# A change to a kernel

A Trainium2 kernel in raw Bass. Each change is traced through the code before it is run; then its result is given, and at the end why.

## The inputs

From the reference program:

~~~python
kernel_name = 'mk_xattn_ffn_d1_seqx_r8_0f091e'
~~~

The reference program's inputs, by name, type and shape:

~~~text
x: float32 [2, 512, 128]
ctx_1024: float32 [2, 77, 128]
mask_Bx1xSxS2_ik1: int32 [2, 1, 512, 77]
L0_xattn_Wv: float32 [8, 8]
L0_xattn_Wk: float32 [8, 8]
L0_xattn_Wq: float32 [8, 8]
L0_xattn_Wo: float32 [128, 128]
L0_xattn_bo: float32 [128]
L0_ffn_router_w: float32 [8, 128]
L0_ffn_w_fc: float32 [8, 512, 128]
L0_ffn_w_proj: float32 [8, 128, 512]
L0_ffn_shared_fc: float32 [512, 128]
L0_ffn_shared_proj: float32 [128, 512]
~~~

## The kernel

This version passes the check below. Parts that the changes do not touch are left out, as marked.

~~~python
from contextlib import ExitStack
import concourse.bass as bass
from concourse import mybir
F32 = mybir.dt.float32
F32R = mybir.dt.float32r
BF16 = mybir.dt.bfloat16
I32 = mybir.dt.int32
ALU = mybir.AluOpType
ACT = mybir.ActivationFunctionType
AX_X = mybir.AxisListType.X
P = 128
B, S, D = 2, 512, 128
NT = B * S // P
TB = S // P
H, HD = 16, 8
SK = 77
SKP = 80
UH = H // 2
JH = 4
NU = NT * 2
UPB = TB * 2
CH = UH * SKP // P
NE = 8
NN = NE + 1
FF = 512
# ... lines 26 to 32 stand in the diff
SMALL = 3 * HD
def xattn_moe(nc, x, ctx_t, mask, small, wo_r, bo, w_all, out):
    ctx = ExitStack()
    with ctx:
        def sb(name, shape, dt):
            return ctx.enter_context(nc.sbuf_tensor(name, shape, dt))
        def sem(name):
            return ctx.enter_context(nc.semaphore(name))
# ... lines 41 to 44 left out
        small_sb = sb("small_sb", [P, SMALL], F32)
        wo_sb = sb("wo_sb", [P, D + NE], F32)
        bo_sb = sb("bo_sb", [P, D], F32)
        ident = sb("ident", [P, P], F32)
        ident_bf = sb("ident_bf", [P, P], BF16)
        head_mask = sb("head_mask", [P, H], F32)
        group_mask = sb("group_mask", [P, JH], F32)
        minus_half = sb("minus_half", [P, TB], F32)
# ... lines 53 to 55 left out
        mv = sb("mv", [P, 2, NT, 2], F32)
        var_eps = sb("var_eps", [P, 2, NT], F32)
        rstd = sb("rstd", [P, 2, NT], F32)
        xn = sb("xn", [P, NT, D], F32)
        xn_hi = sb("xn_hi", [P, B, S], F32R)
        xn_lo = sb("xn_lo", [P, B, S], F32R)
        bd = sb("bd", [P, 3, H, HD], F32)
# ... lines 63 to 67 left out
        vblk_t = sb("vblk_t", [P, B, H, SKP], F32)
        vblk = sb("vblk", [P, B * 2 * CH, P], F32)
        mask_bias = sb("mask_bias", [P, NT, SK], BF16)
        s_max = sb("s_max", [P, 2, UH], F32)
        s_sum = sb("s_sum", [P, 2, UH], F32)
# ... lines 73 to 79 stand in the diff
        x2 = sb("x2", [P, NT, D], F32)
        xn2 = sb("xn2", [P, NT, D], F32)
        xn2_t = sb("xn2_t", [P, B, S], F32)
        x2_hi = sb("x2_hi", [P, B, S], F32R)
        x2_lo = sb("x2_lo", [P, B, S], F32R)
# ... lines 85 to 90 left out
        comb = sb("comb", [P, B, TB, NE], F32)
        root = sb("root", [P, B, TB, NE], F32)
        root_t = sb("root_t", [TB * NE, B, P], F32)
        w_raw = sb("w_raw", [P, 2, 2 * FF], F32)
        w_hi = sb("w_hi", [P, 2, 2 * FF], F32R)
        w_lo = sb("w_lo", [P, 2, 2 * FF], F32R)
        root_b = sb("root_b", [P, 2, B, S], F32)
        xs = sb("xs", [P, B, S], F32)
# ... lines 99 to 105 stand in the diff
        y_out = sb("y_out", [P, NT, D], F32)
        ps = ctx.enter_context(nc.psum_tensor("ps", [P, 8, 512], F32))
        PROB_BANK = (4, 5)
        Y_BANK = (4, 5)
        PV_BANK, MISC_BANK = 6, 7
        x_in = [sem("x_in0"), sem("x_in1")]
        ctx_in, mask_in, small_in, wo_in, bo_in = (sem(n) for n in (
            "ctx_in", "mask_in", "small_in", "wo_in", "bo_in"))
        w_in = [sem("w_in0"), sem("w_in1")]
        root_in = [[sem(f"root_in{q}{h}") for h in range(B)] for q in range(2)]
# ... lines 116 to 123 stand in the diff
        kv_done, kv_read, kq_done, kblk_ready = (sem(n) for n in (
            "kv_done", "kv_read", "kq_done", "kblk_ready"))
        vt_done, vblk_ready = sem("vt_done"), sem("vblk_ready")
        score_done, max_done, sub_done, exp_done, sum_done, rec_done, norm_done = (sem(n) for n in (
            "score_done", "max_done", "sub_done", "exp_done", "sum_done", "rec_done", "norm_done"))
        pt_done, pt_read, pv_half, attn_read, proj_o = (sem(n) for n in (
            "pt_done", "pt_read", "pv_half", "attn_read", "proj_o"))
        x2_done, xt2_done, xn2_read, x2_hi_done, x2_lo_done = (sem(n) for n in (
            "x2_done", "xt2_done", "xn2_read", "x2_hi_done", "x2_lo_done"))
        logit_done, logit_read, rexp_done, comb_done, root_done, root_t_done, root_t_read = (
            sem(n) for n in ("logit_done", "logit_read", "rexp_done", "comb_done", "root_done",
                             "root_t_done", "root_t_read"))
        w_hi_done, w_lo_done = sem("w_hi_done"), sem("w_lo_done")
        xs_done, xs_hi_done, xs_lo_done = sem("xs_done"), sem("xs_hi_done"), sem("xs_lo_done")
        up_done, relu_done, square_done, hid_hi_done, hid_lo_done, down_done = (sem(n) for n in (
            "up_done", "relu_done", "square_done", "hid_hi_done", "hid_lo_done", "down_done"))
        y_read, y_t_done, y_ready = sem("y_read"), sem("y_t_done"), sem("y_ready")
        def at_least(eng, s, n):
            if not isinstance(n, int) or n > 0:
                eng.wait_ge(s, n)
        def heads_of(bank):
            return ps[:, bank, 0:JH * SK].rearrange("p (j k) -> p j k", k=SK)
        def slot_of(n):
            return (n + 1) % 2
        block = ctx.enter_context(nc.Block())
        @block.sync
        def _(sp):
# ... lines 151 to 153 left out
            sp.dma_start(x_sb[:, TB:NT, :], x_v[:, TB:NT, :]).then_inc(x_in[1], 16)
            sp.dma_start(wo_sb[:, :], wo_r).then_inc(wo_in, 16)
            sp.dma_start(bo_sb[:, :], bo.partition_broadcast(P)).then_inc(bo_in, 16)
            for n in range(2):
                sp.dma_start(w_raw[:, slot_of(n), :], w_all[n, :, :]).then_inc(w_in[slot_of(n)], 16)
            def load_w(n, slot):
                at_least(sp, w_lo_done, n - 1)
                sp.dma_start(w_raw[:, slot, :], w_all[n, :, :]).then_inc(w_in[slot], 16)
            def load_root(n, slot, h):
                at_least(sp, xs_done, 2 * (n - 1) + h - 3)
                sp.dma_start(root_b[:, slot, h, :],
                             root_dram[n - 1, h * S:(h + 1) * S].partition_broadcast(P))\
                  .then_inc(root_in[slot][h], 16)
            load_w(2, 1)
            for h in range(B):
                sp.wait_ge(root_t_read, h + 1)
                sp.dma_start(root_dram.rearrange("e (b t p) -> b t e p", b=B, t=TB)[h, :, :, :],
                             root_t[:, h, :]).then_inc(root_out[h], 16)
# ... lines 172 to 185 left out
        def _(pool):
            steps = [0]
            def link(ins):
# ... lines 189 to 215 stand in the diff
            root_inverse(1, 0, 1)
            for i in range(NE):
                last = pool.memset(prio[:, i:i + 1], float(NE - i))
            last.then_inc(const_ready, 1)
            pool.memset(vblk_t[:, :, :, SK:SKP], 0.0).then_inc(const_ready, 1)
# ... lines 221 to 228 stand in the diff
                pool.wait_ge(kv_read, 2)
                pool.tensor_tensor(vblk_t[:, b, :, 0:SK], v_t[:, b, :].unsqueeze(1).broadcast_to([P, H, SK]),
                                   head_mask[:, :].unsqueeze(2).broadcast_to([P, H, SK]),
                                   ALU.mult).then_inc(vblk_t_ready, 1)
            def split_lo(n, slot):
                pool.wait_ge(w_hi_done, n + 1)
                pool.tensor_tensor(w_lo[:, slot, :], w_raw[:, slot, :], w_hi[:, slot, :].bitcast(F32),
                                   ALU.subtract).then_inc(w_lo_done, 1)
            for k in range(NU):
# ... lines 238 to 240 left out
                if k == 4:
                    pool.wait_ge(bo_in, 16)
                    pool.wait_ge(x_in[0], 16)
                    pool.wait_ge(x_in[1], 16)
                    pool.tensor_tensor(x_bo[:, :, :], x_sb[:, :, :],
                                       bo_sb[:, :].unsqueeze(1).broadcast_to([P, NT, D]), ALU.add)\
# ... lines 247 to 253 stand in the diff
            pool.tensor_tensor(root[:, 0, :, :].rearrange("p t e -> p (t e)"),
                               comb[:, 0, :, :].rearrange("p t e -> p (t e)"),
                               plus_half[:, :], ALU.pow).then_inc(root_done, 1)
            root_inverse(3, 1, 1)
            def scale_x(n, slot, turn, h):
                m = 2 * (n - 1) + h
                pool.wait_ge(root_in[slot][h], 16 * turn)
# ... lines 261 to 275 stand in the diff
                          bass.AP(tensor=small.tensor, offset=0, ap=[[0, H], [SMALL, HD], [1, SMALL]]))\
                .then_inc(small_in, 16)
            act.dma_start(ctx_sb[:, :], ctx_t).then_inc(ctx_in, 16)
            act.wait_ge(kv_done, 1)
# ... lines 280 to 289 stand in the diff
                act.activation(prob[:, k % 2, :, :], s_sub[:, k % 2, :, :], ACT.Exp, scale=SCALE)\
                    .then_inc(exp_done, 1)
            def read_transposed(k):
                b, half, qt = k // UPB, k % UPB // TB, k % TB
                if b > 0:
                    act.wait_ge(pv_half, half + 1)
                at = 0
                for i, cnt in enumerate((3, CH - 3)):
                    act.wait_ge(pt_done, 2 * k + i + 1)
                    act.activation(prob_t[:, half, at:at + cnt, qt * P:(qt + 1) * P],
                                   ps[:, PROB_BANK[i], 0:cnt * P].rearrange("p (c q) -> p c q", q=P),
                                   ACT.Copy).then_inc(pt_read, 1)
                    at += cnt
            def read_attn(b):
                act.wait_ge(pv_half, 2 * b + 2)
                if b > 0:
# ... lines 306 to 312 stand in the diff
                act.activation(w_hi[:, slot, :], w_raw[:, slot, :], ACT.Copy).then_inc(w_hi_done, 1)
# ... lines 314 to 339 stand in the diff
                at_least(act, square_done, i - 1)
                act.activation(hid_r[:, f % 2, :], ps[:, f, :], ACT.Relu).then_inc(relu_done, 1)
# ... lines 342 to 371 stand in the diff
        @block.vector
        def _(dve):
            steps = [0]
            def link(ins):
                steps[0] += 1
                ins.then_inc(dve_step, 1)
                dve.wait_ge(dve_step, steps[0])
            def layer_norm_stats(which, src, g):
                for t in range(g * TB, (g + 1) * TB):
                    last = dve.bn_stats(stats[:, which, t, :], src[:, t, :])
                link(last)
                for t in range(g * TB, (g + 1) * TB):
                    last = dve.bn_aggr(mv[:, which, t, :], stats[:, which, t, :])
                link(last)
                dve.tensor_scalar(var_eps[:, which, g * TB:(g + 1) * TB], mv[:, which, g * TB:(g + 1) * TB, 1],
                                  EPS, None, ALU.add).then_inc(var_ready, 1)
# ... lines 388 to 403 stand in the diff
            dve.wait_ge(kq_done, 1)
            link(dve.tensor_tensor(
                kblk[:, :, :, :],
                ps[:, PROB_BANK[1], 0:B * SK].rearrange("p (b k) -> p b k", k=SK).unsqueeze(2)
                .broadcast_to([P, B, JH, SK]),
                group_mask[:, :].unsqueeze(1).unsqueeze(3).broadcast_to([P, B, JH, SK]), ALU.mult))
# ... lines 410 to 416 stand in the diff
                                  ps[:, 2 * (k % 2):2 * (k % 2) + 2, 0:JH * SK]
                                  .rearrange("p g (j k) -> p g j k", k=SK), AX_X, ALU.max)\
                    .then_inc(max_done, 1)
            def scores_sub(k):
                dve.wait_ge(max_done, k + 1)
                at_least(dve, exp_done, k - 1)
                dve.tensor_tensor(s_sub[:, k % 2, :, :].rearrange("p (g j) k -> p g j k", j=JH),
# ... lines 424 to 426 left out
                                  .broadcast_to([P, 2, JH, SK]), ALU.subtract).then_inc(sub_done, 1)
            def probs_sum(k):
                dve.wait_ge(exp_done, k + 1)
                dve.tensor_reduce(s_sum[:, k % 2, :], prob[:, k % 2, :, :], AX_X, ALU.add).then_inc(sum_done, 1)
# ... lines 431 to 434 left out
            def residual(b):
                dve.wait_ge(proj_o, b + 1)
                dve.wait_ge(xbo_ready, 1)
                dve.tensor_tensor(x2[:, b * TB:(b + 1) * TB, :],
                                  ps[:, MISC_BANK, :].rearrange("p (t d) -> p t d", d=D),
                                  x_bo[:, b * TB:(b + 1) * TB, :], ALU.add).then_inc(x2_done, 1)
                dve.wait_ge(x2_done, b + 1)
            def split_x2(b):
                dve.wait_ge(xn2_read, b + 1)
                dve.tensor_copy(x2_hi[:, b, :], xn2_t[:, b, :]).then_inc(x2_hi_done, 1)
                dve.wait_ge(x2_hi_done, b + 1)
                dve.tensor_tensor(x2_lo[:, b, :], xn2_t[:, b, :], x2_hi[:, b, :].bitcast(F32), ALU.subtract)\
                    .then_inc(x2_lo_done, 1)
            for k in range(NU + 1):
# ... lines 449 to 456 left out
                if k == 0:
                    dve.wait_ge(x_in[1], 16)
                    layer_norm_stats(0, x_sb, 1)
# ... lines 460 to 475 stand in the diff
                    .then_inc(logit_read, 1)
            def over_experts(a):
                return a.unsqueeze(2).broadcast_to([P, TB, NE])
            def router_top2(b):
# ... lines 480 to 493 left out
                link(dve.tensor_reduce(r_s[:, 5, :], r_a[:, :, :], AX_X, ALU.max))
                link(dve.tensor_tensor(r_a[:, :, :], r_a[:, :, :], over_experts(r_s[:, 5, :]), ALU.is_equal))
                link(dve.tensor_tensor(r_s[:, 6, :], r_s[:, 2, :], r_s[:, 4, :], ALU.add))
                link(dve.tensor_scalar(r_s[:, 6, :], r_s[:, 6, :], 1e-9, None, ALU.max))
                link(dve.reciprocal(r_s[:, 7, :], r_s[:, 6, :]))
# ... lines 499 to 514 stand in the diff
                dve.wait_ge(xs_done, m + 1)
                if not isinstance(n, int) or n > 1:
                    dve.wait_ge(up_done, FT * (2 * n + h - 1))
                dve.tensor_copy(xs_hi[:, h, :], xs[:, h, :]).then_inc(xs_hi_done, 1)
                dve.wait_ge(xs_hi_done, m + 1)
                dve.tensor_tensor(xs_lo[:, h, :], xs[:, h, :], xs_hi[:, h, :].bitcast(F32), ALU.subtract)\
                    .then_inc(xs_lo_done, 1)
            def split_w(n, slot, wturn):
# ... lines 523 to 551 stand in the diff
                                  ps[:, (PV_BANK, MISC_BANK)[h], :].rearrange("p (t d) -> p t d", d=D),
                                  x2[:, h * TB:(h + 1) * TB, :], ALU.add).then_inc(y_ready, 1)
        @block.tensor
        def _(pe):
# ... lines 556 to 559 left out
            pe.wait_ge(bd_ready, 3)
            pe.wait_ge(ctx_in, 16)
            def bd_of(i):
                return bd[:, i, :, :].rearrange("p h e -> p (h e)")
            pe.matmul(ps[:, PROB_BANK[0], 0:B * SK], lhsT=bd_of(0), rhs=ctx_sb[:, :], start=True, stop=True)
            pe.matmul(ps[:, PROB_BANK[0], 256:256 + B * SK], lhsT=bd_of(2), rhs=ctx_sb[:, :],
                      start=True, stop=True).then_inc(kv_done, 1)
            pe.wait_ge(kv_read, 1)
# ... lines 568 to 585 stand in the diff
                    r0, r1 = 32 * g, 32 * g + 32
                    dst = heads_of(2 * (k % 2) + i)
                    q = slice(qt * P, (qt + 1) * P)
                    pe.matmul(dst, lhsT=ident_bf[:, :],
                              rhs=mask_bias[:, b * TB + qt, :].unsqueeze(1).broadcast_to([P, JH, SK]),
                              start=True, stop=False)
                    last = three(dst, xn_hi[r0:r1, b, q], xn_lo[r0:r1, b, q],
                                 kblk_hi[r0:r1, b, :, :], kblk_lo[r0:r1, b, :, :], False, True)
                last.then_inc(score_done, 1)
            def transpose_probs(k):
# ... lines 596 to 602 stand in the diff
                                       rows[:, c * P:(c + 1) * P], ident[:, :])
                    if c in (2, CH - 1):
                        ins.then_inc(pt_done, 1)
            def pv(b, c):
                half = c // CH
                if c % CH == 0:
                    pe.wait_ge(pt_read, 2 * (UPB * b + TB * (half + 1)))
                    pe.wait_ge(vblk_ready, 5)
                    if b > 0 and c == 0:
                        pe.wait_ge(attn_read, b)
                ins = pe.matmul(ps[:, PV_BANK, :], lhsT=vblk[:, b * 2 * CH + c, :],
                                rhs=prob_t[:, half, c % CH, :], start=(c == 0), stop=(c == 2 * CH - 1))
                if c % CH == CH - 1:
                    ins.then_inc(pv_half, 1)
            def project_out(b):
                pe.wait_ge(attn_read, b + 1)
                if b == 0:
# ... lines 620 to 633 stand in the diff
                    transpose_x(1, xn, 1, PV_BANK, xt_done)
# ... lines 635 to 641 stand in the diff
                    at_least(pe, vblk_ready, r)
                    pe.wait_ge(const_ready, 2)
                    flat = vblk_t[:, :, :, :].rearrange("p b h k -> p (b h k)")
                    for j in range(4):
                        c = 4 * r + j
# ... lines 647 to 672 stand in the diff
                pe.wait_ge(root_done, b + 1)
                if b == 0:
                    pe.wait_ge(xn2_read, 2)
                else:
                    pe.wait_ge(root_t_read, b)
                pe.transpose(ps[0:TB * NE, MISC_BANK, 0:P], root[:, b, :, :].rearrange("p t e -> p (t e)"),
                             ident[:, :]).then_inc(root_t_done, 1)
# ... lines 680 to 685 stand in the diff
                if f == 0:
                    if first:
                        pe.wait_ge(x2_lo_done, h + 1)
                    else:
                        pe.wait_ge(xs_lo_done, 2 * (n - 1) + h + 1)
                hi, lo = (x2_hi, x2_lo) if first else (xs_hi, xs_lo)
                w = slice(f * P, (f + 1) * P)
                three(ps[:, f, :], w_hi[:, slot, w], w_lo[:, slot, w], hi[:, h, :], lo[:, h, :], True, True)\
# ... lines 694 to 730 stand in the diff
                bank = (PV_BANK, MISC_BANK)[h]
                for t in range(TB):
                    last = pe.transpose(ps[:, bank, t * P:(t + 1) * P], y_t[:, h, t * P:(t + 1) * P], ident[:, :])
                last.then_inc(y_t_done, 1)
def kernel(x, ctx_1024, mask_Bx1xSxS2_ik1, L0_xattn_Wv, L0_xattn_Wk, L0_xattn_Wq, L0_xattn_Wo, L0_xattn_bo,
# ... lines 736 to 739 left out
    up = np.concatenate([np.asarray(L0_ffn_shared_fc)[None], np.asarray(L0_ffn_w_fc)]).transpose(0, 2, 1)
    down = np.concatenate([np.asarray(L0_ffn_shared_proj)[None], np.asarray(L0_ffn_w_proj)])
    down = down.reshape(NN, D, FT, P).transpose(0, 3, 2, 1).reshape(NN, P, FF)
# ... lines 743 to 761 left out
~~~

## The check

Each version is built for the chip and then run in the instruction-level simulator with its race detector on. The run must end, and the outputs must be finite and agree with the reference within bounds. A version can fail by a data race, a semaphore race, a deadlock, NaN or inf, wrong values, a read of memory that it has not written, or a refusal by the build. The simulator fills memory that was never written with NaN and refuses most reads of bytes that still belong to an earlier tile. The race detector takes semaphore waits and drains, with what follows from them, as order. Queue order serves between TensorE's matmuls and transposes, except in the row-tile case below; on another engine it does not order a compute instruction's write after an earlier compute instruction's read, whatever the distance. It also counts as data races, when nothing orders them, two engines on one PSUM bank and 32-partition quadrant, reads included; two matmuls from different row tiles of one tiling mode into one bank and quadrant; and two Pool instructions in which different Q7 cores both read or both write the same 16 partitions, the cores being counted from each operand's start partition. A wait on an engine's compute instruction covers its earlier compute instructions. Most reads of SBUF or PSUM bytes last written under another tensor's name are refused, padding included.

## Change 1, to the kernel above

~~~diff
--- before.py
+++ after.py
@@ -26,7 +26,9 @@
 FT = FF // P
 BPN = B * FT
 NB = NN * BPN
-LAG = 2
+LAG = FT
+TLAG = 3
+PNR = 4
 EPS = 1e-5
 MASKED = -1e20
 SCALE = 1.0 / float(D) ** 0.5
@@ -73,7 +75,7 @@
         s_rec = sb("s_rec", [P, 2, UH], F32)
         s_sub = sb("s_sub", [P, 2, UH, SK], F32)
         prob = sb("prob", [P, 2, UH, SK], F32)
-        prob_n = sb("prob_n", [P, 2, UH, SKP], F32)
+        prob_n = sb("prob_n", [P, PNR, UH, SKP], F32)
         prob_t = sb("prob_t", [P, 2, CH, S], F32)
         attn_t = sb("attn_t", [P, S], F32)
         x_bo = sb("x_bo", [P, NT, D], F32)
@@ -99,7 +101,7 @@
         xs_hi = sb("xs_hi", [P, B, S], F32R)
         xs_lo = sb("xs_lo", [P, B, S], F32R)
         hid_r = sb("hid_r", [P, 2, S], F32)
-        hid = sb("hid", [P, 2, S], F32)
+        hid = sb("hid", [P, FT, S], F32)
         hid_hi = sb("hid_hi", [P, FT, S], F32R)
         hid_lo = sb("hid_lo", [P, FT, S], F32R)
         y_t = sb("y_t", [P, B, S], F32)
@@ -116,8 +118,8 @@
         root_out = [sem("root_out0"), sem("root_out1")]
         out_done = sem("out_done")
         pool_step, dve_step = sem("pool_step"), sem("dve_step")
-        ident_ready, const_ready, bd_ready, group_ready = (sem(n) for n in (
-            "ident_ready", "const_ready", "bd_ready", "group_ready"))
+        ident_ready, const_ready, bd_ready, head_ready = (sem(n) for n in (
+            "ident_ready", "const_ready", "bd_ready", "head_ready"))
         bias_ready, xbo_ready, vblk_t_ready = sem("bias_ready"), sem("xbo_ready"), sem("vblk_t_ready")
         var_ready, rstd_ready, xn_ready = sem("var_ready"), sem("rstd_ready"), sem("xn_ready")
         xt_done, xn_hi_done, xn_lo_done = sem("xt_done"), sem("xn_hi_done"), sem("xn_lo_done")
@@ -189,27 +191,22 @@
                 steps[0] += 1
                 ins.then_inc(pool_step, 1)
                 pool.wait_ge(pool_step, steps[0])
-            link(pool.memset(ident[:, :], 0.0))
-            link(pool.affine_select(out=ident[:, :], in_=ident[:, :], compare_op=ALU.not_equal, fill=1.0,
-                                    base=0, pattern=[[-1, P]], channel_multiplier=1))
-            pool.tensor_copy(ident_bf[:, :], ident[:, :]).then_inc(ident_ready, 1)
-            link(pool.memset(minus_half[:, :], -0.5))
             link(pool.memset(head_mask[:, :], 1.0))
             link(pool.affine_select(out=head_mask[:, :], in_=head_mask[:, :], compare_op=ALU.is_ge, fill=0.0,
                                     base=0, pattern=[[-HD, H]], channel_multiplier=1))
-            link(pool.affine_select(out=head_mask[:, :], in_=head_mask[:, :], compare_op=ALU.is_ge, fill=0.0,
-                                    base=HD - 1, pattern=[[HD, H]], channel_multiplier=-1))
-            pool.wait_ge(small_in, 16)
-            for i in range(3):
-                pool.tensor_tensor(bd[:, i, :, :],
-                                   small_sb[:, i * HD:(i + 1) * HD].unsqueeze(1).broadcast_to([P, H, HD]),
-                                   head_mask[:, :].unsqueeze(2).broadcast_to([P, H, HD]),
-                                   ALU.mult).then_inc(bd_ready, 1)
+            pool.affine_select(out=head_mask[:, :], in_=head_mask[:, :], compare_op=ALU.is_ge, fill=0.0,
+                               base=HD - 1, pattern=[[HD, H]], channel_multiplier=-1).then_inc(head_ready, 1)
+            link(pool.memset(ident[:, :], 0.0))
+            pool.affine_select(out=ident[:, :], in_=ident[:, :], compare_op=ALU.not_equal, fill=1.0,
+                               base=0, pattern=[[-1, P]], channel_multiplier=1).then_inc(ident_ready, 1)
+            link(pool.memset(minus_half[:, :], -0.5))
             def root_inverse(i, which, g):
                 pool.wait_ge(var_ready, i + 1)
                 pool.tensor_tensor(rstd[:, which, g * TB:(g + 1) * TB], var_eps[:, which, g * TB:(g + 1) * TB],
                                    minus_half[:, :], ALU.pow).then_inc(rstd_ready, 1)
             root_inverse(0, 0, 0)
+            pool.wait_ge(ident_ready, 1)
+            pool.tensor_copy(ident_bf[:, :], ident[:, :]).then_inc(ident_ready, 1)
             pool.wait_ge(mask_in, 16)
             pool.tensor_scalar(mask_bias[:, :, :], mask_sb[:, :, :], 0.0, MASKED, ALU.is_equal, ALU.mult)\
                 .then_inc(bias_ready, 1)
@@ -221,8 +218,8 @@
             pool.memset(prob_n[:, :, :, SK:SKP], 0.0).then_inc(const_ready, 1)
             def normalise(k):
                 pool.wait_ge(rec_done, k + 1)
-                at_least(pool, pt_done, 2 * (k - 1))
-                pool.tensor_tensor(prob_n[:, k % 2, :, 0:SK], prob[:, k % 2, :, :],
+                at_least(pool, pt_done, 2 * (k - PNR + 1))
+                pool.tensor_tensor(prob_n[:, k % PNR, :, 0:SK], prob[:, k % 2, :, :],
                                    s_rec[:, k % 2, :].unsqueeze(2).broadcast_to([P, UH, SK]),
                                    ALU.mult).then_inc(norm_done, 1)
             def v_blocks(b):
@@ -247,7 +244,7 @@
                         .then_inc(xbo_ready, 1)
                 if k in (8, 10):
                     split_lo((k - 8) // 2, slot_of((k - 8) // 2))
-                if k == 13:
+                if k == 14:
                     root_inverse(2, 1, 0)
             pool.wait_ge(comb_done, 1)
             link(pool.memset(plus_half[:, :], 0.5))
@@ -261,15 +258,12 @@
                 at_least(pool, xs_lo_done, m - 1)
                 pool.tensor_tensor(xs[:, h, :], xn2_t[:, h, :], root_b[:, slot, h, :], ALU.mult)\
                     .then_inc(xs_done, 1)
-            def network(n, slot, turn):
-                if not isinstance(n, int) or n > 0:
-                    scale_x(n, slot, turn, 1)
-                    if not isinstance(n, int) or n < NN - 1:
-                        split_lo(n + 1, 1 - slot)
-                if not isinstance(n, int) or n < NN - 1:
-                    scale_x(n + 1, 1 - slot, turn + (1 - (1 - slot)), 0)
-            for n in range(NN):
-                network(n, slot_of(n), (n + 1) // 2)
+            scale_x(1, 0, 1, 0)
+            scale_x(1, 0, 1, 1)
+            for n in range(1, NN - 1):
+                for h in range(B):
+                    scale_x(n + 1, slot_of(n + 1), (n + 2) // 2, h)
+                split_lo(n + 1, slot_of(n + 1))
         @block.scalar
         def _(act):
             act.dma_start(small_sb[:, :],
@@ -280,10 +274,10 @@
             act.activation(k_t[:, :], ps[:, PROB_BANK[0], 0:B * SK], ACT.Copy).then_inc(kv_read, 1)
             act.activation(v_t[:, :, :].rearrange("p b k -> p (b k)"),
                            ps[:, PROB_BANK[0], 256:256 + B * SK], ACT.Copy).then_inc(kv_read, 1)
-            def xn_high(b, bank):
-                act.wait_ge(xt_done, b + 1)
-                act.activation(xn_hi[:, b, :], ps[:, bank, :], ACT.Copy).then_inc(xn_hi_done, 1)
-            xn_high(0, MISC_BANK)
+            for t in range(TB):
+                act.wait_ge(xt_done, t + 1)
+                act.activation(xn_hi[:, 0, t * P:(t + 1) * P], ps[:, MISC_BANK, t * P:(t + 1) * P], ACT.Copy)\
+                    .then_inc(xn_hi_done, 1)
             def exps(k):
                 act.wait_ge(sub_done, k + 1)
                 at_least(act, norm_done, k - 1)
@@ -306,7 +300,7 @@
                     act.wait_ge(proj_o, b)
                 act.activation(attn_t[:, :], ps[:, PV_BANK, :], ACT.Copy).then_inc(attn_read, 1)
             def read_xn2(b):
-                act.wait_ge(xt2_done, b + 1)
+                act.wait_ge(xt2_done, TB * (b + 1))
                 act.activation(xn2_t[:, b, :], ps[:, MISC_BANK, :], ACT.Copy).then_inc(xn2_read, 1)
             def split_hi(n, slot):
                 act.wait_ge(w_in[slot], 16)
@@ -314,26 +308,26 @@
             def router_exp(b):
                 act.wait_ge(logit_read, b + 1)
                 act.activation(r_exp[:, b, :, :], r_exp[:, b, :, :], ACT.Exp).then_inc(rexp_done, 1)
-            for k in range(NU + 2):
+            for k in range(NU + TLAG):
+                if k == 14:
+                    read_attn(0)
                 if k < NU:
                     exps(k)
                 if k == 3:
-                    xn_high(1, PV_BANK)
+                    act.wait_ge(xt_done, NT)
+                    act.activation(xn_hi[:, 1, :], ps[:, PV_BANK, :], ACT.Copy).then_inc(xn_hi_done, 1)
                 if 3 <= k < 8:
                     r = k - 3
                     act.wait_ge(vt_done, r + 1)
                     act.activation(vblk[:, 4 * r:4 * r + 4, :],
                                    ps[:, MISC_BANK, :].rearrange("p (c q) -> p c q", q=P), ACT.Copy)\
                         .then_inc(vblk_ready, 1)
-                if k >= 2:
-                    read_transposed(k - 2)
+                if k >= TLAG:
+                    read_transposed(k - TLAG)
                 if k in (8, 9):
                     split_hi(k - 8, slot_of(k - 8))
-                if k == 13:
-                    read_attn(0)
-            read_xn2(0)
-            read_attn(1)
-            router_exp(0)
+                if k == 17:
+                    read_xn2(0)
             def relu(n, h, f):
                 i = BPN * n + FT * h + f
                 act.wait_ge(up_done, i + 1)
@@ -342,30 +336,47 @@
             def square(n, h, f):
                 i = BPN * n + FT * h + f
                 act.wait_ge(relu_done, i + 1)
-                at_least(act, hid_lo_done, i - 1)
-                act.activation(hid[:, f % 2, :], hid_r[:, f % 2, :], ACT.Square).then_inc(square_done, 1)
-            def network(n):
+                at_least(act, hid_lo_done, i - 3)
+                act.activation(hid[:, f, :], hid_r[:, f % 2, :], ACT.Square).then_inc(square_done, 1)
+            def read_root(b):
+                act.wait_ge(root_t_done, b + 1)
+                act.activation(root_t[:, b, :], ps[0:TB * NE, MISC_BANK, 0:P], ACT.Copy).then_inc(root_t_read, 1)
+            relu(0, 0, 0)
+            router_exp(0)
+            relu(0, 0, 1)
+            square(0, 0, 0)
+            square(0, 0, 1)
+            read_attn(1)
+            relu(0, 0, 2)
+            square(0, 0, 2)
+            relu(0, 0, 3)
+            square(0, 0, 3)
+            read_xn2(1)
+            relu(0, 1, 0)
+            router_exp(1)
+            relu(0, 1, 1)
+            square(0, 1, 0)
+            read_root(0)
+            relu(0, 1, 2)
+            square(0, 1, 1)
+            relu(0, 1, 3)
+            square(0, 1, 2)
+            for n in range(1, NN):
                 for h in range(B):
                     for f in range(FT):
                         relu(n, h, f)
-                        square(n, h, f)
-                        extra(n, h, f)
-            def extra(n, h, f):
-                if (n, h, f) == (0, 0, 2):
-                    read_xn2(1)
-                if (n, h, f) == (0, 1, 0):
-                    router_exp(1)
-                if (n, h, f) == (0, 1, 1):
-                    act.wait_ge(root_t_done, 1)
-                    act.activation(root_t[:, 0, :], ps[0:TB * NE, MISC_BANK, 0:P], ACT.Copy).then_inc(root_t_read, 1)
-                if (n, h, f) == (1, 0, 1):
-                    act.wait_ge(comb_done, 2)
-                    act.activation(root[:, 1, :, :], comb[:, 1, :, :], ACT.Sqrt).then_inc(root_done, 1)
-                if (n, h, f) == (1, 0, 2):
-                    act.wait_ge(root_t_done, 2)
-                    act.activation(root_t[:, 1, :], ps[0:TB * NE, MISC_BANK, 0:P], ACT.Copy).then_inc(root_t_read, 1)
-            for n in range(NN):
-                network(n)
+                        if f > 0:
+                            square(n, h, f - 1)
+                        elif h > 0:
+                            square(n, h - 1, FT - 1)
+                        else:
+                            square(n - 1, B - 1, FT - 1)
+                        if (n, h, f) == (1, 0, 1):
+                            act.wait_ge(comb_done, 2)
+                            act.activation(root[:, 1, :, :], comb[:, 1, :, :], ACT.Sqrt).then_inc(root_done, 1)
+                        if (n, h, f) == (1, 0, 2):
+                            read_root(1)
+            square(NN - 1, B - 1, FT - 1)
             for h in range(B):
                 act.wait_ge(down_done, NB if h else NB - FT)
                 act.activation(y_t[:, h, :], ps[:, Y_BANK[h], :], ACT.Copy).then_inc(y_read, 1)
@@ -388,16 +399,17 @@
             def layer_norm_apply(i, which, src, dst, g):
                 dve.wait_ge(rstd_ready, i + 1)
                 for t in range(g * TB, (g + 1) * TB):
-                    last = dve.tensor_scalar(dst[:, t, :], src[:, t, :], mv[:, which, t, 0:1],
-                                             rstd[:, which, t:t + 1], ALU.subtract, ALU.mult)
-                last.then_inc(xn_ready, 1)
-            def xn_low(b, bank):
-                dve.wait_ge(xn_hi_done, b + 1)
-                dve.tensor_tensor(xn_lo[:, b, :], ps[:, bank, :], xn_hi[:, b, :].bitcast(F32),
-                                  ALU.subtract).then_inc(xn_lo_done, 1)
+                    dve.tensor_scalar(dst[:, t, :], src[:, t, :], mv[:, which, t, 0:1],
+                                      rstd[:, which, t:t + 1], ALU.subtract, ALU.mult).then_inc(xn_ready, 1)
+            dve.wait_ge(head_ready, 1)
+            dve.wait_ge(small_in, 16)
+            for i in range(3):
+                dve.tensor_tensor(bd[:, i, :, :],
+                                  small_sb[:, i * HD:(i + 1) * HD].unsqueeze(1).broadcast_to([P, H, HD]),
+                                  head_mask[:, :].unsqueeze(2).broadcast_to([P, H, HD]),
+                                  ALU.mult).then_inc(bd_ready, 1)
             dve.wait_ge(x_in[0], 16)
             layer_norm_stats(0, x_sb, 0)
-            dve.wait_ge(bd_ready, 1)
             link(dve.tensor_reduce(group_mask[:, :], head_mask[:, :].rearrange("p (g j) -> p j g", j=JH),
                                    AX_X, ALU.add))
             layer_norm_apply(0, 0, x_sb, xn, 0)
@@ -410,7 +422,10 @@
             link(dve.tensor_copy(kblk_hi[:, :, :, :], kblk[:, :, :, :]))
             dve.tensor_tensor(kblk_lo[:, :, :, :], kblk[:, :, :, :], kblk_hi[:, :, :, :].bitcast(F32),
                               ALU.subtract).then_inc(kblk_ready, 1)
-            xn_low(0, MISC_BANK)
+            for t in range(TB):
+                dve.wait_ge(xn_hi_done, t + 1)
+                dve.tensor_tensor(xn_lo[:, 0, t * P:(t + 1) * P], ps[:, MISC_BANK, t * P:(t + 1) * P],
+                                  xn_hi[:, 0, t * P:(t + 1) * P].bitcast(F32), ALU.subtract).then_inc(xn_lo_done, 1)
             def scores_max(k):
                 dve.wait_ge(score_done, k + 1)
                 dve.tensor_reduce(s_max[:, k % 2, :].rearrange("p (g j) -> p g j", j=JH),
@@ -460,16 +475,18 @@
                 if k == 1:
                     layer_norm_apply(1, 0, x_sb, xn, 1)
                 if k == 4:
-                    xn_low(1, PV_BANK)
-                if k == 13:
+                    dve.wait_ge(xn_hi_done, TB + 1)
+                    dve.tensor_tensor(xn_lo[:, 1, :], ps[:, PV_BANK, :], xn_hi[:, 1, :].bitcast(F32),
+                                      ALU.subtract).then_inc(xn_lo_done, 1)
+                if k == 15:
                     residual(0)
                     layer_norm_stats(1, x2, 0)
-                if k == 14:
+                if k == 16:
                     layer_norm_apply(2, 1, x2, xn2, 0)
             split_x2(0)
             def router_sub(b):
                 dve.wait_ge(logit_done, b + 1)
-                logits = ps[:, PV_BANK, 0:TB * NE].rearrange("p (t e) -> p t e", e=NE)
+                logits = ps[:, (MISC_BANK, PV_BANK)[b], 0:TB * NE].rearrange("p (t e) -> p t e", e=NE)
                 link(dve.tensor_reduce(r_s[:, 0, :], logits, AX_X, ALU.max))
                 dve.tensor_tensor(r_exp[:, b, :, :], logits,
                                   r_s[:, 0, :].unsqueeze(2).broadcast_to([P, TB, NE]), ALU.subtract)\
@@ -499,16 +516,15 @@
                 link(dve.tensor_tensor(r_a[:, :, :], r_a[:, :, :], r_b[:, :, :], ALU.add))
                 link(dve.tensor_tensor(r_c[:, :, :], r_p[:, :, :], over_experts(r_s[:, 7, :]), ALU.mult))
                 dve.tensor_tensor(comb[:, b, :, :], r_c[:, :, :], r_a[:, :, :], ALU.mult).then_inc(comb_done, 1)
-            dve.wait_ge(const_ready, 1)
-            router_sub(0)
-            router_top2(0)
-            def split_hid(n, h, f):
+            def hid_high(n, h, f):
                 i = BPN * n + FT * h + f
                 dve.wait_ge(square_done, i + 1)
                 at_least(dve, down_done, i - 3)
-                dve.tensor_copy(hid_hi[:, f, :], hid[:, f % 2, :]).then_inc(hid_hi_done, 1)
+                dve.tensor_copy(hid_hi[:, f, :], hid[:, f, :]).then_inc(hid_hi_done, 1)
+            def hid_low(n, h, f):
+                i = BPN * n + FT * h + f
                 dve.wait_ge(hid_hi_done, i + 1)
-                dve.tensor_tensor(hid_lo[:, f, :], hid[:, f % 2, :], hid_hi[:, f, :].bitcast(F32),
+                dve.tensor_tensor(hid_lo[:, f, :], hid[:, f, :], hid_hi[:, f, :].bitcast(F32),
                                   ALU.subtract).then_inc(hid_lo_done, 1)
             def split_xs(n, h):
                 m = 2 * (n - 1) + h
@@ -523,29 +539,49 @@
                 dve.wait_ge(w_in[slot], 16 * wturn)
                 dve.wait_ge(down_done, BPN * (n - 1))
                 dve.tensor_copy(w_hi[:, slot, :], w_raw[:, slot, :]).then_inc(w_hi_done, 1)
-            def network(n, slot, wturn):
+            dve.wait_ge(const_ready, 1)
+            router_sub(0)
+            router_top2(0)
+            hid_high(0, 0, 0)
+            hid_high(0, 0, 1)
+            hid_low(0, 0, 0)
+            hid_low(0, 0, 1)
+            residual(1)
+            layer_norm_stats(1, x2, 1)
+            hid_high(0, 0, 2)
+            layer_norm_apply(3, 1, x2, xn2, 1)
+            hid_low(0, 0, 2)
+            hid_high(0, 0, 3)
+            hid_low(0, 0, 3)
+            split_x2(1)
+            router_sub(1)
+            hid_high(0, 1, 0)
+            router_top2(1)
+            hid_high(0, 1, 1)
+            hid_low(0, 1, 0)
+            split_xs(1, 0)
+            hid_high(0, 1, 2)
+            hid_low(0, 1, 1)
+            hid_high(0, 1, 3)
+            hid_low(0, 1, 2)
+            for n in range(1, NN):
+                slot = slot_of(n)
                 for h in range(B):
                     for f in range(FT):
-                        split_hid(n, h, f)
-                        if (n, h, f) == (0, 0, 0):
-                            residual(1)
-                            layer_norm_stats(1, x2, 1)
-                        if (n, h, f) == (0, 0, 1):
-                            layer_norm_apply(3, 1, x2, xn2, 1)
-                        if (n, h, f) == (0, 0, 2):
-                            split_x2(1)
-                        if (n, h, f) == (0, 0, 3):
-                            router_sub(1)
-                        if (n, h, f) == (0, 1, 0):
-                            router_top2(1)
-                        if h == 0 and f == 2 and n > 0:
+                        hid_high(n, h, f)
+                        if f > 0:
+                            hid_low(n, h, f - 1)
+                        elif h > 0:
+                            hid_low(n, h - 1, FT - 1)
+                        else:
+                            hid_low(n - 1, B - 1, FT - 1)
+                        if h == 0 and f == 1:
                             split_xs(n, 1)
-                        if h == 0 and f == 3 and 0 < n < NN - 1:
-                            split_w(n + 1, 1 - slot, wturn)
-                        if h == 1 and f == 2 and n < NN - 1:
+                        if h == 0 and f == 3 and n < NN - 1:
+                            split_w(n + 1, 1 - slot, (n + 1) // 2 + 1)
+                        if h == 1 and f == 1 and n < NN - 1:
                             split_xs(n + 1, 0)
-            for n in range(NN):
-                network(n, slot_of(n), (n + 1) // 2 + 1)
+            hid_low(NN - 1, B - 1, FT - 1)
             for h in range(B):
                 dve.wait_ge(y_t_done, h + 1)
                 dve.tensor_tensor(y_out[:, h * TB:(h + 1) * TB, :],
@@ -568,18 +604,22 @@
             pe.matmul(ps[:, PROB_BANK[1], 0:B * SK], lhsT=bd_of(1), rhs=k_t[:, :],
                       start=True, stop=True).then_inc(kq_done, 1)
             def transpose_x(i, src, g, bank, done):
-                pe.wait_ge(xn_ready, i + 1)
                 for t in range(TB):
-                    last = pe.transpose(ps[:, bank, t * P:(t + 1) * P], src[:, g * TB + t, :], ident[:, :])
-                last.then_inc(done, 1)
+                    pe.wait_ge(xn_ready, TB * i + t + 1)
+                    pe.transpose(ps[:, bank, t * P:(t + 1) * P], src[:, g * TB + t, :], ident[:, :])\
+                        .then_inc(done, 1)
             pe.wait_ge(ident_ready, 1)
             transpose_x(0, xn, 0, MISC_BANK, xt_done)
+            pe.wait_ge(ident_ready, 2)
             pe.wait_ge(bias_ready, 1)
             def scores(k):
                 b, half, qt = k // UPB, k % UPB // TB, k % TB
-                if k % UPB == 0:
-                    pe.wait_ge(xn_lo_done, b + 1)
+                if k < TB:
+                    pe.wait_ge(xn_lo_done, k + 1)
+                if k == 0:
                     pe.wait_ge(kblk_ready, 1)
+                if k == UPB:
+                    pe.wait_ge(xn_lo_done, TB + 1)
                 at_least(pe, sub_done, k - 1)
                 for i in range(2):
                     g = 2 * half + i
@@ -596,7 +636,7 @@
                 pe.wait_ge(norm_done, k + 1)
                 pe.wait_ge(const_ready, 3)
                 at_least(pe, pt_read, 2 * k)
-                rows = prob_n[:, k % 2, :, :].rearrange("p h k -> p (h k)")
+                rows = prob_n[:, k % PNR, :, :].rearrange("p h k -> p (h k)")
                 for c in range(CH):
                     i, at = (0, c) if c < 3 else (1, c - 3)
                     ins = pe.transpose(ps[:, PROB_BANK[i], at * P:(at + 1) * P],
@@ -620,14 +660,14 @@
                     pe.wait_ge(wo_in, 16)
                     pe.wait_ge(vblk_ready, 5)
                 else:
-                    pe.wait_ge(xn2_read, b)
+                    pe.wait_ge(logit_read, b)
                 for t in range(TB):
                     last = pe.matmul(ps[:, MISC_BANK, t * P:(t + 1) * P], lhsT=attn_t[:, t * P:(t + 1) * P],
                                      rhs=wo_sb[:, 0:D], start=True, stop=True)
                 last.then_inc(proj_o, 1)
             pv_at = {7: (0, (0, 1)), 8: (0, (2, 3)), 9: (0, (4,)), 11: (0, (5, 6)), 12: (0, (7, 8)), 13: (0, (9,)),
                      15: (1, (0, 1)), 16: (1, (2, 3)), 17: (1, (4,))}
-            for k in range(NU + 2):
+            for k in range(NU + TLAG):
                 if k < NU:
                     scores(k)
                 if k == 3:
@@ -635,7 +675,7 @@
                 if 3 <= k < 8:
                     r = k - 3
                     if r == 0:
-                        pe.wait_ge(xn_lo_done, 1)
+                        pe.wait_ge(xn_lo_done, TB)
                         pe.wait_ge(vblk_t_ready, 1)
                     if r == 2:
                         pe.wait_ge(vblk_t_ready, 2)
@@ -647,26 +687,25 @@
                         last = pe.transpose(ps[:, MISC_BANK, j * P:(j + 1) * P], flat[:, c * P:(c + 1) * P],
                                             ident[:, :])
                     last.then_inc(vt_done, 1)
-                if k >= 2:
-                    transpose_probs(k - 2)
+                if k >= TLAG:
+                    transpose_probs(k - TLAG)
                 if k in pv_at:
                     b, chunks = pv_at[k]
                     if k == 7:
-                        pe.wait_ge(xn_lo_done, 2)
+                        pe.wait_ge(xn_lo_done, TB + 1)
                     for c in chunks:
                         pv(b, c)
-                if k == 14:
+                if k == 15:
                     project_out(0)
-            pe.wait_ge(x2_done, 1)
-            transpose_x(2, xn2, 0, MISC_BANK, xt2_done)
-            for c in range(CH, 2 * CH):
-                pv(1, c)
+                if k == 17:
+                    pe.wait_ge(x2_done, 1)
+                    transpose_x(2, xn2, 0, MISC_BANK, xt2_done)
             def logits(b):
                 pe.wait_ge(xn2_read, b + 1)
-                if b == 0:
+                if b == 1:
                     pe.wait_ge(attn_read, 2)
                 for t in range(TB):
-                    last = pe.matmul(ps[:, PV_BANK, t * NE:(t + 1) * NE], lhsT=xn2_t[:, b, t * P:(t + 1) * P],
+                    last = pe.matmul(ps[:, (MISC_BANK, PV_BANK)[b], t * NE:(t + 1) * NE], lhsT=xn2_t[:, b, t * P:(t + 1) * P],
                                      rhs=wo_sb[:, D:D + NE], start=True, stop=True)
                 last.then_inc(logit_done, 1)
             def transpose_root(b):
@@ -680,6 +719,8 @@
             def up(n, slot, h, f):
                 i = BPN * n + FT * h + f
                 first = isinstance(n, int) and n == 0
+                if isinstance(i, int) and i < FT:
+                    pe.wait_ge(sub_done, NU - 1 + f // 2)
                 at_least(pe, relu_done, i - 3)
                 if h == 0 and f == 0:
                     pe.wait_ge(w_lo_done, n + 1)
@@ -694,37 +735,45 @@
                     .then_inc(up_done, 1)
             def down(n, slot, h, f):
                 i = BPN * n + FT * h + f
+                if isinstance(i, int) and i == 0:
+                    pe.wait_ge(pt_read, 2 * NU)
                 pe.wait_ge(hid_lo_done, i + 1)
                 w = slice(FF + f * P, FF + (f + 1) * P)
                 three(ps[:, Y_BANK[h], :], w_hi[:, slot, w], w_lo[:, slot, w], hid_hi[:, f, :], hid_lo[:, f, :],
                       isinstance(n, int) and n == 0 and f == 0, isinstance(n, int) and n == NN - 1 and f == FT - 1)\
                     .then_inc(down_done, 1)
-            def network(n, slot):
-                for j in range(BPN):
-                    up(n, slot, j // FT, j % FT)
-                    if j >= LAG:
-                        down(n, slot, (j - LAG) // FT, (j - LAG) % FT)
-                    elif not isinstance(n, int) or n > 0:
-                        down(n - 1, 1 - slot, 1, j + FT - LAG)
-                    extra(n, j)
-            def extra(n, j):
-                if (n, j) == (0, 0):
-                    project_out(1)
-                if (n, j) == (0, 2):
-                    pe.wait_ge(x2_done, 2)
-                    transpose_x(3, xn2, 1, MISC_BANK, xt2_done)
-                if (n, j) == (0, 3):
-                    logits(1)
-                if (n, j) == (0, 5):
-                    transpose_root(0)
-                if (n, j) == (1, 1):
-                    transpose_root(1)
             logits(0)
-            pe.wait_ge(sub_done, NU)
-            pe.wait_ge(pt_read, 2 * NU)
-            for n in range(NN):
-                network(n, slot_of(n))
-            for f in range(FT - LAG, FT):
+            up(0, 1, 0, 0)
+            up(0, 1, 0, 1)
+            for c in range(CH, 2 * CH):
+                pv(1, c)
+            up(0, 1, 0, 2)
+            project_out(1)
+            up(0, 1, 0, 3)
+            down(0, 1, 0, 0)
+            down(0, 1, 0, 1)
+            pe.wait_ge(x2_done, 2)
+            transpose_x(3, xn2, 1, MISC_BANK, xt2_done)
+            down(0, 1, 0, 2)
+            logits(1)
+            down(0, 1, 0, 3)
+            up(0, 1, 1, 0)
+            up(0, 1, 1, 1)
+            transpose_root(0)
+            up(0, 1, 1, 2)
+            up(0, 1, 1, 3)
+            for n in range(1, NN):
+                slot = slot_of(n)
+                for h in range(B):
+                    for f in range(FT):
+                        up(n, slot, h, f)
+                        if h > 0:
+                            down(n, slot, h - 1, f)
+                        else:
+                            down(n - 1, 1 - slot, B - 1, f)
+                        if (n, h, f) == (1, 0, 1):
+                            transpose_root(1)
+            for f in range(FT):
                 down(NN - 1, slot_of(NN - 1), 1, f)
             for h in range(B):
                 pe.wait_ge(y_read, h + 1)
~~~

### Trace

**Step 1. The diff, hunk by hunk.**
- Constants: `LAG = FT`, `TLAG = 3`, `PNR = 4`.
- `prob_n` goes from 2 to 4 slots, and `hid` from 2 to 4.
- `group_ready` is replaced by `head_ready`.
- Pool prologue: `head_mask` comes first, `ident` and `ident_bf` each increment `ident_ready`, and the `bd` products move to Vector.
- `normalise` uses `k % PNR`, and `root_inverse(2)` moves to k=14.
- The Pool tail loop is reordered: `scale_x` before `split_lo`.
- Scalar: `xn_hi` for b=0 is read in four slices of MISC_BANK. `read_transposed` lags by 3, and the relu/square schedule is unrolled.
- Vector: `bd`, per-tile `xn_ready`, sliced `xn_lo`, residual at 15, split `hid_high`/`hid_low`, and a new order.
- `router_sub` and `logits` use MISC_BANK for b=0.
- Tensor: per-tile transposes that each increment `done`, new waits in `scores`, `up` and `down`, and an unrolled n=0 schedule.

**Step 2. Space.** `prob_n` grows by 2·8·80·4 = 5120 B and `hid` by 2·512·4 = 4096 B, so 9216 B per partition. The printed large tensors come to about 186,600 B. Several allocations are left out, so the total cannot be formed. Growth is small, and no printed line shows an overflow.

**Step 3. Pool prologue.** Does anything on Pool read `head_mask` before its last `affine_select` ends? `link(pool.memset(ident...))` waits on a later Pool instruction, which covers it, and `v_blocks` comes later. Vector reads it after `dve.wait_ge(head_ready, 1)`. `ident_bf` is copied after `pool.wait_ge(ident_ready, 1)`. PE waits 1 for `ident` and 2 for `ident_bf`, and both increments come from Pool in order. The removed `bd_ready` wait before `group_mask` is replaced by `head_ready`.

**Step 4. `bd` on Vector.** All operands are SBUF F32. Three increments meet `pe.wait_ge(bd_ready, 3)`. Vector's x statistics then follow `small_in`, which depends on a DMA only, so no cycle arises.

**Step 5. Counts for the transposes.** `xn_ready` reaches 4, 8, 12, 16. `TB * i + t + 1` gives 1..4, 5..8, 9..12, 13..16. `xt_done` is 4 after i=0 and 8 = `NT` after i=1. `xt2_done` is 4 then 8, matching `TB * (b + 1)`. The counts agree.

**Step 6. Who is on MISC_BANK (bank 7) during the first transposes?** PE runs, for t = 0..3:
`pe.wait_ge(xn_ready, TB * i + t + 1)` then `pe.transpose(ps[:, bank, t * P:(t + 1) * P], ...).then_inc(done, 1)`.
Scalar runs `act.wait_ge(xt_done, t + 1)` then reads `ps[:, MISC_BANK, t * P:(t + 1) * P]`.
- t=0: PE writes columns 0..127, and `xt_done` = 1. Scalar may start reading columns 0..127.
- PE's next wait is `xn_ready >= 2`, which Vector raises from `layer_norm_apply` with no reference to Scalar. PE then writes columns 128..255 of bank 7, all 128 partitions.

Is PE's t=1 write ordered with Scalar's t=0 read? PE has no wait on `xn_hi_done` here. Scalar waited only for `xt_done >= 1`, so the t=1 transpose is not covered. Neither direction is ordered. The columns are disjoint, but the Trainium skill's PSUM page says the collision unit is bank × 32-partition quadrant, disjoint columns included, and the check counts it as a race.

**Step 7. Could Scalar be held until all four transposes are done by something else?** Scalar's earlier waits are `kv_done` and its own reads. `kv_done` precedes the transposes on PE. Nothing in the printed lines holds it, and the loop's own wait value of 1 would be pointless if it were held.

**Step 8. A second pair in the same bank.** Vector waits `xn_hi_done >= t + 1`, then reads slice t of bank 7. Scalar may meanwhile read slice t+1, since it waits only for `xt_done`. Vector's t=0 read can also meet PE's later writes. Reads against reads of two engines count too. The old version read the whole bank after one final increment, which ordered all three engines.

**Step 9. Later use of bank 7 and bank 6.** `xn` for b=1 waits `NT`, then `TB + 1`, so it uses whole bank 6 and is ordered. `read_xn2` waits for all four transposes. `logits(0)` writes bank 7 after `xn2_read` 1. `project_out(1)` waits `logit_read` 1, incremented by Vector's last logits read. `logits(1)` on bank 6 waits `attn_read` 2. These close.

**Step 10. Probability ring.** Slot k%4 was last used by k−4, whose transposes give `pt_done` = 2(k−3), equal to `2 * (k - PNR + 1)`. For k=4 that is 2, and for k=15 it is 24. `pv` at PE trip 7 needs `pt_read` 8, reached by `read_transposed(3)` at trip 6. At 11 it needs 16, reached at 10. At 15 it needs 24, reached at 14. `read_attn(0)` at 14 follows PE's trip 13.

**Step 11. Banks 0..3 and 4 at the FFN start.** `up` for f=0,1 waits `sub_done` 15, which frees k=14's banks 0,1. For f=2,3 it waits 16, freeing banks 2,3. `down` 0 waits `pt_read` 32 before bank 4.

**Step 12. Deadlock in the unrolled part.** `hid_high` i needs `down_done` i−3. PE has issued down i−4 by the trip of up i, so down i−4 needs only older `hid_lo`. `square` needs `hid_lo_done` i−3, also older. For n=0, `residual(1)` needs `proj_o` 2, issued after up 2, which needs no unfinished relu. `transpose_x(3)` needs `rstd_ready` 4 from Pool after `comb_done` 1. `split_xs(n+1, 0)` at h=1, f=1 needs `up_done` 8n+4, reached before up (n,1,1). No cycle is seen. The lines of the sync queue that issue `load_root` are left out.

**Step 13. Weighing.** The fault is in the prologue and exists on every schedule as missing order: PE writes slice t+1 of bank 7 while Scalar reads slice t, and Scalar and Vector read that bank unordered. It comes before the FFN work, and no build refusal or hang was found ahead of it. The forecast is a data race by PSUM bank conflict on MISC_BANK.

Verdict before the run: it fails with a data race (chance of passing: 4 in 100).

### Result

The version failed with a data race.

~~~text
PsumBankConflict: PSUM bank conflict (core 0): Activation READ(ps) and the earlier PE WRITE(ps) both use PSUM bank 7, partitions 0-31, and nothing orders them: the earlier instruction is PE instruction #7 and engine Activation is only synchronized with PE instructions through #4.
Prior Instruction I-1693 :  PE Matmult wait:S[xn_ready]>=4 out=[dt.float32@ps_set+3968:[[4096, 128], [1, 128]]] in=[dt.float32@ident_set:[[128, 128], [1, 128]], dt.float32@xn_set+384:[[1024, 128], [1, 128]]] start_tensor_calc=True stop_tensor_calc=True is_transpose=True tile_size=(128, 128) tile_position=(0, 0)  update:S[xt_done]++1
Current Instruction I-276 : ACT Activation wait:S[xt_done]>=1 out=[dt.float32r@xn_hi_set:[[1024, 128], [1, 128]]] in=[dt.float32@ps_set+3584:[[4096, 128], [1, 128]], 0, 1, 0] func=ActivationFunctionType.Copy  update:S[xn_hi_done]++1
~~~

## Trying a fix

Step 6 found it, step 8 its sibling. PE #7, `xn_ready` >= 4, is the t=3 transpose; Activation, `xt_done` >= 1, reads slice 0 of bank 7, synchronized through #4 only. Scalar must await all TB transposes, and Vector all TB Scalar reads.

~~~diff
--- before.py
+++ after.py
@@ -276,5 +276,5 @@
                            ps[:, PROB_BANK[0], 256:256 + B * SK], ACT.Copy).then_inc(kv_read, 1)
             for t in range(TB):
-                act.wait_ge(xt_done, t + 1)
+                act.wait_ge(xt_done, TB)
                 act.activation(xn_hi[:, 0, t * P:(t + 1) * P], ps[:, MISC_BANK, t * P:(t + 1) * P], ACT.Copy)\
                     .then_inc(xn_hi_done, 1)
@@ -424,5 +424,5 @@
                               ALU.subtract).then_inc(kblk_ready, 1)
             for t in range(TB):
-                dve.wait_ge(xn_hi_done, t + 1)
+                dve.wait_ge(xn_hi_done, TB)
                 dve.tensor_tensor(xn_lo[:, 0, t * P:(t + 1) * P], ps[:, MISC_BANK, t * P:(t + 1) * P],
                                   xn_hi[:, 0, t * P:(t + 1) * P].bitcast(F32), ALU.subtract).then_inc(xn_lo_done, 1)
~~~

Bank 7 then passes whole from PE to Scalar to Vector, and PE writes it again only after `xn_lo_done` reaches TB. Four transposes and four Scalar reads supply both counts, and neither needs a later score, so no cycle arises. `xn_lo_done` still rises per slice for `scores`. The remaining risk is a hidden fault in the reordered FFN part, where the recounted waits close, or in the left-out sync queue. Chance of passing: 87 in 100.

The patched version passed the check.

The pass confirms that both new waits together close the fault in the simulator; neither was run alone, and the patched version was not run on a chip. It is a cure. It gives up the overlap among transposes, Scalar reads and Vector subtractions, but keeps the per-slice `scores` waits. "Scalar must await all TB transposes" holds only while the four slices share bank 7. The left-out sync queue caused no failure.

## Why change 1 failed

The deciding rule is stated by the Trainium skill's PSUM page and applied by the check: two engines on one bank and quadrant collide, disjoint columns and pairs of reads included. Before the change, one `xt_done` increment after the fourth transpose and one whole-bank read by Scalar, then one by Vector, ordered the accesses.

A chip would be at risk too: the skill page reports error 1004 and mostly wrong data for colliding readers when the accesses overlap in time. Such an overlap in this kernel was not run.

The trace in hindsight. The forecast was right. Step 6 decided it: no wait on `xn_hi_done` separates the transposes from Scalar's slice read. It used t=1, while the message names the t=3 transpose against the same t=0 read.

Step 2 is imprecise in "about 186,600 B": the printed tensors of at least 1 KiB sum to 185,680 B, and all printed ones to 188,656 B. Its growth of 9216 B is right.

Step 8's Scalar/Vector conflict was a second fault in the code, not named by the message. The patched version closes it with Vector's wait for TB Scalar reads.

The patched version leaves the rest of the change alone, so its pass settles steps 10 to 12 for the simulator. Step 12 rested partly on the left-out `load_root` calls, and step 2 on left-out allocations.

To carry over. When one whole-bank PSUM handoff is cut into per-slice increments, check every pair of engines that may be on the bank at once, two readers included. Slices in the same bank and quadrant need an order between the two engines, and disjoint columns do not replace it.
